# Filler matmuls on TensorE during the first trips of the attention pipeline, to keep its clock up

A Trainium2 kernel in raw Bass, reviewed for correctness before it was run.

## The reference

~~~python
import numpy as np
import jax
import jax.numpy as jnp
def _softmax(x, axis=-1):
    return jax.nn.softmax(x, axis=axis)
def _gelu(x):
    return jax.nn.gelu(x, approximate=True)
def _silu(x):
    return jax.nn.silu(x)
def _sigmoid(x):
    return jax.nn.sigmoid(x)
def _layernorm(x, axis=-1, eps=1e-05):
    m = jnp.mean(x, axis=axis, keepdims=True)
    v = jnp.var(x, axis=axis, keepdims=True)
    return (x - m) / jnp.sqrt(v + eps)
def _scatter_add(tgt, idx, src, axis=0):
    return tgt.at[idx].add(src)
def _segment_sum(src, seg, n):
    return jax.ops.segment_sum(src, seg, n)
kernel_name = 'mk_decoder_postln_d1_seqx_r8_d0281f'
def setup_inputs(seed: int=0):
    np.random.seed(seed)
    _w = jnp.asarray
    def _rec_inputs():
        import jax
        import jax.numpy as jnp
        _rk = jax.random.key(seed)
        x = 7.22e-05 + 1 * jax.random.normal(jax.random.fold_in(_rk, 1), (16, 128, 256), jnp.float32)
        _lenS = 128 - jax.random.randint(jax.random.fold_in(_rk, 7), (16,), 0, max(1, 128 // 4) + 1, jnp.int32)
        _lenS2 = 128 - jax.random.randint(jax.random.fold_in(_rk, 8), (16,), 0, max(1, 128 // 4) + 1, jnp.int32)
        _ctx_512P = jax.random.normal(jax.random.fold_in(_rk, 11), (16, 16, 64), jnp.float32)
        _ctx_512c = jax.random.dirichlet(jax.random.fold_in(_rk, 511), 0.3 * jnp.ones((16,), jnp.float32), (16, 128))
        _ctx_512t = jnp.einsum('bsk,bkd->bsd', _ctx_512c, _ctx_512P)
        _ctx_512t = _ctx_512t * jax.lax.rsqrt(jnp.mean(jnp.square(_ctx_512t)) + 1e-12) * 0.953939
        ctx_512 = -0.000514642 + 1.00011 * (_ctx_512t + 0.3 * jax.random.normal(jax.random.fold_in(_rk, 611), (16, 128, 64), jnp.float32))
        return (x, ctx_512)
    x, ctx_512 = _rec_inputs()
    def _L0_attn_setup():
        import jax, jax.numpy as jnp
        import numpy as np
        B, S, E, H = (2, 256, 256, 16)
        HD = E // H
        INIT_LAMBDA = 0.8
        def rope_cos_sin(seqlen, head_dim, dtype):
            inv = 1.0 / 10000.0 ** (jnp.arange(0, head_dim, 2, dtype=jnp.float32) / head_dim)
            ang = jnp.arange(seqlen, dtype=jnp.float32)[:, None] * inv[None, :]
            ang = jnp.concatenate([ang, ang], axis=-1)
            return (jnp.cos(ang).astype(dtype), jnp.sin(ang).astype(dtype))
        def apply_rope(x, cos, sin):
            d = x.shape[-1]
            x1, x2 = (x[..., :d // 2], x[..., d // 2:])
            rot = jnp.concatenate([-x2, x1], axis=-1)
            return x * cos + rot * sin
        key = jax.random.key(seed)
        ks = jax.random.split(key, 9)
        return {'x': jax.random.normal(ks[0], (B, S, E), jnp.float32), 'w_qkv': jax.random.normal(ks[1], (3 * E, E), jnp.float32) * 0.02, 'wo': jax.random.normal(ks[2], (E, E), jnp.float32) * 0.02, 'lambda_q1': jax.random.normal(ks[3], (HD,), jnp.float32) * 0.1, 'lambda_q2': jax.random.normal(ks[4], (HD,), jnp.float32) * 0.1, 'lambda_k1': jax.random.normal(ks[5], (HD,), jnp.float32) * 0.1, 'lambda_k2': jax.random.normal(ks[6], (HD,), jnp.float32) * 0.1, 'gamma': jnp.ones((E,), jnp.float32), 'beta': jnp.zeros((E,), jnp.float32)}
    _L0_attn_all = _L0_attn_setup()
    _L0_attn_in = {k: v for k, v in _L0_attn_all.items() if k in ('w_qkv', 'wo', 'lambda_q1', 'lambda_q2', 'lambda_k1', 'lambda_k2', 'gamma', 'beta')}
    del _L0_attn_all
    def _L0_xattn_setup():
        import jax, jax.numpy as jnp
        import numpy as np
        import math
        NUM_Q_HEADS = 32
        NUM_KV_HEADS = 8
        key = jax.random.key(seed)
        k1, k2, k3 = jax.random.split(key, 3)
        B, S, E = (2, 256, 256)
        kv_E = NUM_KV_HEADS * (E // NUM_Q_HEADS)
        q = jax.random.normal(k1, (B, S, E), dtype=jnp.float32)
        k = jax.random.normal(k2, (B, S, kv_E), dtype=jnp.float32)
        v = jax.random.normal(k3, (B, S, kv_E), dtype=jnp.float32)
        return {'q': q, 'k': k, 'v': v}
    _L0_xattn_all = _L0_xattn_setup()
    _L0_xattn_in = {k: v for k, v in _L0_xattn_all.items() if k in ()}
    del _L0_xattn_all
    def _L0_ffn_setup():
        import jax, jax.numpy as jnp
        import numpy as np
        E, TOPK, H, I, NSH = (8, 2, 256, 640, 2)
        B, S = (2, 128)
        key = jax.random.key(seed)
        ks = jax.random.split(key, 8)
        sc = 0.02
        return {'x': jax.random.normal(ks[0], (B, S, H), dtype=jnp.float32), 'w_router': jax.random.normal(ks[1], (E, H), dtype=jnp.float32), 'wg': jax.random.normal(ks[2], (E, I, H), dtype=jnp.float32) * sc, 'wu': jax.random.normal(ks[3], (E, I, H), dtype=jnp.float32) * sc, 'wd': jax.random.normal(ks[4], (E, H, I), dtype=jnp.float32) * sc, 'sg': jax.random.normal(ks[5], (NSH, I, H), dtype=jnp.float32) * sc, 'su': jax.random.normal(ks[6], (NSH, I, H), dtype=jnp.float32) * sc, 'sd': jax.random.normal(ks[7], (NSH, H, I), dtype=jnp.float32) * sc}
    _L0_ffn_all = _L0_ffn_setup()
    _L0_ffn_in = {k: v for k, v in _L0_ffn_all.items() if k in ('w_router', 'wg', 'wu', 'wd', 'sg', 'su', 'sd')}
    del _L0_ffn_all
    return {'x': x, 'ctx_512': ctx_512, 'L0_attn_w_qkv': _L0_attn_in['w_qkv'], 'L0_attn_wo': _L0_attn_in['wo'], 'L0_attn_lambda_q1': _L0_attn_in['lambda_q1'], 'L0_attn_lambda_q2': _L0_attn_in['lambda_q2'], 'L0_attn_lambda_k1': _L0_attn_in['lambda_k1'], 'L0_attn_lambda_k2': _L0_attn_in['lambda_k2'], 'L0_attn_gamma': _L0_attn_in['gamma'], 'L0_attn_beta': _L0_attn_in['beta'], 'L0_ffn_w_router': _L0_ffn_in['w_router'], 'L0_ffn_wg': _L0_ffn_in['wg'], 'L0_ffn_wu': _L0_ffn_in['wu'], 'L0_ffn_wd': _L0_ffn_in['wd'], 'L0_ffn_sg': _L0_ffn_in['sg'], 'L0_ffn_su': _L0_ffn_in['su'], 'L0_ffn_sd': _L0_ffn_in['sd']}
def reference(x, ctx_512, L0_attn_w_qkv, L0_attn_wo, L0_attn_lambda_q1, L0_attn_lambda_q2, L0_attn_lambda_k1, L0_attn_lambda_k2, L0_attn_gamma, L0_attn_beta, L0_ffn_w_router, L0_ffn_wg, L0_ffn_wu, L0_ffn_wd, L0_ffn_sg, L0_ffn_su, L0_ffn_sd):
    import jax
    import jax.numpy as jnp
    def _L0_attn_ref(x, w_qkv, wo, lambda_q1, lambda_q2, lambda_k1, lambda_k2, gamma, beta):
        import jax, jax.numpy as jnp
        import numpy as np
        B, S, E, H = (2, 256, 256, 16)
        HD = E // H
        INIT_LAMBDA = 0.8
        def rope_cos_sin(seqlen, head_dim, dtype):
            inv = 1.0 / 10000.0 ** (jnp.arange(0, head_dim, 2, dtype=jnp.float32) / head_dim)
            ang = jnp.arange(seqlen, dtype=jnp.float32)[:, None] * inv[None, :]
            ang = jnp.concatenate([ang, ang], axis=-1)
            return (jnp.cos(ang).astype(dtype), jnp.sin(ang).astype(dtype))
        def apply_rope(x, cos, sin):
            d = x.shape[-1]
            x1, x2 = (x[..., :d // 2], x[..., d // 2:])
            rot = jnp.concatenate([-x2, x1], axis=-1)
            return x * cos + rot * sin
        b, s, e = x.shape
        hd = e // H
        scaler = hd ** (-0.5)
        qkv = x @ w_qkv.T
        q, k, v = jnp.split(qkv, 3, axis=-1)
        to_heads = lambda t: t.reshape(b, s, H, hd).transpose(0, 2, 1, 3)
        q, k, v = (to_heads(q), to_heads(k), to_heads(v))
        cos, sin = rope_cos_sin(s, hd, x.dtype)
        q = apply_rope(q, cos, sin)
        k = apply_rope(k, cos, sin)
        q1, q2 = jnp.split(q, 2, axis=-1)
        k1, k2 = jnp.split(k, 2, axis=-1)
        lam = (jnp.exp(jnp.sum(lambda_q1 * lambda_k1)) - jnp.exp(jnp.sum(lambda_q2 * lambda_k2)) + INIT_LAMBDA).astype(x.dtype)
        add_mask = jnp.triu(jnp.ones((s, s), x.dtype), k=1)
        def sdpa(qh, kh):
            scores = jnp.einsum('bhqd,bhkd->bhqk', qh, kh) * scaler + add_mask
            p = jax.nn.softmax(scores, axis=-1)
            return jnp.einsum('bhqk,bhkd->bhqd', p, v)
        out = sdpa(q1, k1) - lam * sdpa(q2, k2)
        y = out.transpose(0, 2, 1, 3).reshape(b, e, s)
        yg = y.reshape(b, H, e // H * s)
        mean = jnp.mean(yg, axis=-1, keepdims=True)
        var = jnp.var(yg, axis=-1, keepdims=True)
        yn = ((yg - mean) * jax.lax.rsqrt(var + 1e-05)).reshape(b, e, s)
        yn = yn * gamma[None, :, None] + beta[None, :, None]
        y = (yn * (1.0 - INIT_LAMBDA)).reshape(b, s, e)
        return y @ wo.T
    def _L0_xattn_ref(q, k, v):
        import jax, jax.numpy as jnp
        import numpy as np
        import math
        NUM_Q_HEADS = 32
        NUM_KV_HEADS = 8
        B, S, E = q.shape
        H, KV = (NUM_Q_HEADS, NUM_KV_HEADS)
        D = E // H
        G = H // KV
        scale = math.sqrt(D)
        qh = q.reshape(B, S, KV, G, D).transpose(0, 2, 3, 1, 4)
        kh = k.reshape(B, S, KV, D).transpose(0, 2, 1, 3)
        vh = v.reshape(B, S, KV, D).transpose(0, 2, 1, 3)
        scores = jnp.einsum('bkgsd,bktd->bkgst', qh, kh) / scale
        weights = jax.nn.softmax(scores, axis=-1)
        out = jnp.einsum('bkgst,bktd->bkgsd', weights, vh)
        return out.transpose(0, 3, 1, 2, 4).reshape(B, S, E)
    def _L0_ffn_ref(x, w_router, wg, wu, wd, sg, su, sd):
        import jax, jax.numpy as jnp
        import numpy as np
        E, TOPK, H, I, NSH = (8, 2, 256, 640, 2)
        B, S = (2, 128)
        b, s, h = x.shape
        xt = x.reshape(-1, h)
        T = xt.shape[0]
        logits = jnp.einsum('th,eh->te', xt.astype(jnp.float32), w_router.astype(jnp.float32))
        scores = jax.nn.sigmoid(logits)
        topk_w, topk_i = jax.lax.top_k(scores, TOPK)
        topk_w = topk_w / jnp.sum(topk_w, axis=-1, keepdims=True)
        comb = jnp.zeros((T, E), dtype=xt.dtype)
        comb = comb.at[jnp.arange(T)[:, None], topk_i].add(topk_w.astype(xt.dtype))
        gate = jax.nn.silu(jnp.einsum('th,eih->tei', xt, wg))
        up = jnp.einsum('th,eih->tei', xt, wu)
        expert_out = jnp.einsum('tei,ehi->teh', gate * up, wd)
        out = jnp.einsum('te,teh->th', comb, expert_out)
        sgate = jax.nn.silu(jnp.einsum('th,jih->tji', xt, sg))
        sup = jnp.einsum('th,jih->tji', xt, su)
        out = out + jnp.einsum('tji,jhi->th', sgate * sup, sd)
        return out.reshape(b, s, h)
    x = _layernorm(x + _L0_attn_ref(x, L0_attn_w_qkv, L0_attn_wo, L0_attn_lambda_q1, L0_attn_lambda_q2, L0_attn_lambda_k1, L0_attn_lambda_k2, L0_attn_gamma, L0_attn_beta), axis=-1)
    x = _layernorm(x + _L0_xattn_ref(x, ctx_512, ctx_512), axis=-1)
    x = _layernorm(x + _L0_ffn_ref(x, L0_ffn_w_router, L0_ffn_wg, L0_ffn_wu, L0_ffn_wd, L0_ffn_sg, L0_ffn_su, L0_ffn_sd), axis=-1)
    return x
_drawn_inputs = setup_inputs
def setup_inputs(seed=0):
    import zlib
    import numpy as np
    out = dict(_drawn_inputs(seed))
    spreads = {'L0_attn_gamma': (1.0, 0.6), 'L0_attn_beta': (0.0, 0.8)}
    factors = {'L0_attn_lambda_q1': 21.755,
     'L0_attn_lambda_q2': 5.432,
     'L0_attn_lambda_k2': 4.435,
     'L0_ffn_w_router': 3.423,
     'L0_ffn_wg': 3.0,
     'L0_ffn_wu': 2.961,
     'L0_ffn_wd': 2.969}
    for name, (base, spread) in spreads.items():
        noise = np.random.default_rng([zlib.crc32(name.encode()), seed]).standard_normal(out[name].shape)
        drawn = base * np.exp(spread * noise) if base else spread * noise
        out[name] = jnp.asarray(drawn.astype(out[name].dtype))
    for name, factor in factors.items():
        out[name] = (out[name] * factor).astype(out[name].dtype)
    return out
~~~

## The kernel before

This version passed the check below.

Parts that the change does not touch are left out, as marked.

~~~python
from contextlib import ExitStack
import concourse.bass as bass
from concourse import mybir
F32 = mybir.dt.float32
F16 = mybir.dt.float16
ALU = mybir.AluOpType
ACT = mybir.ActivationFunctionType
AX = mybir.AxisListType
P = 128
B, S, E = 16, 128, 256
T = B * S
EC = E // P
HEADS = 16
KV, GRP = 8, 4
SUB, SD = 32, 8
CTX = KV * SD
SLOTS = 32
USED = 3 * SD
NC, NI = SUB // 4, 4
FILLS = 8
WSCALE = 256.0
INIT_LAMBDA = 0.8
LN_EPS = 1e-5
NE, NSH, TOPK, I = 8, 2, 2, 640
NX = NE + NSH
IC = I // P
PW = EC * I
HALVES = ((0, 3), (3, 5))
G = 4
NG, GT = B // G, G * P
STEPS = NSH * IC
TILES = T * TOPK // P + NE - 1
ROWS = TILES * P
RW = E + 2
XR = 4
LOADS = 8
RINGS = (
    (2, (("cm", 4, 2), ("cm", 4, 3), ("cm", 4, 4), ("cm", 4, 5), ("cm", 4, 6), ("cm", 4, 7), ("am", 1, 0),
         ("am", 1, 1), ("am", 1, 2), ("am", 1, 3), ("am", 1, 4), ("am", 1, 5), ("am", 1, 6), ("am", 1, 7),
         ("cm", 3, 0), ("cm", 3, 1))),
    (2, (("ae", 2, 0), ("ae", 2, 1), ("ae", 2, 2), ("ae", 2, 3), ("ae", 2, 4), ("ae", 2, 5), ("ae", 2, 6),
         ("ae", 2, 7), ("ce", 4, 0), ("ce", 4, 1), ("ce", 4, 2), ("ce", 4, 3), ("ce", 4, 4), ("ce", 4, 5),
         ("ce", 4, 6), ("ce", 4, 7))),
    (1, (("aqT", 1, 0), ("akT", 1, 0), ("v", 1, 0), ("xT", 0, 0), ("qk", 0, 0), ("are", 1, 0))),
    (1, (("rt", 7, 0), ("cre", 4, 0), ("x2T", 6, 0), ("ckT", 3, 0), ("cqT", 3, 0))),
    (1, (("apv0", 2, 0), ("abk0", 2, 0), ("cpv0", 4, 0), ("cbk0", 4, 0))),
    (1, (("yT", 3, 0), ("cbk1", 5, 0), ("out", 3, 0), ("apv1", 2, 0), ("abk1", 2, 0), ("gm", 2, 0), ("cpv1", 4, 0))),
)
ITERATIONS = B + 7
class Steps:
    def __init__(self, sem, n, b, k=0):
        self.sem, self.n, self.b, self.k = sem, n, b, k
    def mark(self, ins):
        self.k += 1
        assert self.k <= self.n
        ins.then_inc(self.sem, 1)
    def wait(self, eng):
        eng.wait_ge(self.sem, self.b * self.n + self.k)
class Turns:
    def __init__(self, rings, readers):
        self.readers, self.at, self.last = readers, {}, {}
        for size, names in rings:
            order = [(x, n - s, f) for n in range(ITERATIONS) for x, s, f in names if 0 <= n - s < B]
            for i, key in enumerate(order):
                self.at[key] = i
                self.last[key] = order[i - size] if i >= size else None
    def place(self, name, b, f=0):
        return self.at[name, b, f]
    def wait(self, pe, name, b, f=0):
        key = self.last[name, b, f]
        if key:
            sem, per = self.readers[key[0]]
            pe.wait_ge(sem, per * key[1] + (key[2] + 1 if per == FILLS else per))
class Attention:
    pass
def build(nc, a, out):
    ctx = ExitStack()
    sems = ExitStack()
    with sems, ctx:
        def sb(name, shape, dt=F32):
            return ctx.enter_context(nc.sbuf_tensor(name, shape, dt))
        def sem(name):
            return sems.enter_context(nc.semaphore(name))
        x_row = sb("x_row", [P, B, RW])
        x_all = x_row[:, :, 0:E]
        wst = sb("wst", [P, 2, PW])
        wsh = sb("wsh", [P, NSH, 3, 2, PW], F16)
        xin = sb("xin", [P, XR, RW])
        lg = sb("lg", [P, B, NE])
        id16, id32 = sb("id16", [P, P], F16), sb("id32", [P, P])
        mhalf, eps = sb("mhalf", [P, 1]), sb("eps", [P, 1])
        ps = ctx.enter_context(nc.psum_tensor("ps", [P, 8, 512], F32))
        top = ctx
        ctx = ExitStack()
        ctx_all = sb("ctx_all", [P, B, CTX])
        zero = sb("zero", [P, RW])
        wq_hi, wq_lo = sb("wq_hi", [P, EC, 3 * E], F16), sb("wq_lo", [P, EC, 3 * E], F16)
        wo_hi, wo_lo = sb("wo_hi", [P, EC, E], F16), sb("wo_lo", [P, EC, E], F16)
        wr_hi, wr_lo = sb("wr_hi", [P, EC, NE], F16), sb("wr_lo", [P, EC, NE], F16)
        wr_st = sb("wr_st", [P, EC, NE])
        cos, sin = sb("cos", [P, HEADS]), sb("sin", [P, HEADS])
        mask4 = sb("mask4", [P, P], F16)
        grp8 = sb("grp8", [P, P])
        gam, bet = sb("gam", [P, EC]), sb("bet", [P, EC])
        lam_in = sb("lam_in", [P, 4, HEADS])
        lam_pr, lam_s, lam = sb("lam_pr", [P, 2, HEADS]), sb("lam_s", [P, 2]), sb("lam", [P, 1])
        def attention_tiles(p, vheads):
            t = Attention()
            t.qs, t.ks = sb(p + "qs", [P, SUB, SLOTS], F16), sb(p + "ks", [P, SUB, SLOTS], F16)
            t.qm, t.qt, t.kt = (sb(p + n, [P, NC, P], F16) for n in ("qm", "qt", "kt"))
            t.v = sb(p + "v", [P, vheads, SLOTS])
            t.pt = sb(p + "pt", [P, FILLS, NI, P])
            t.ot = sb(p + "ot", [P, 2, 512])
            t.rd = sb(p + "rd", [P, SUB])
            t.t1, t.y = sb(p + "t1", [P, E]), sb(p + "y", [P, E])
            t.bn, t.mv = sb(p + "bn", [P, 6]), sb(p + "mv", [P, 2])
            t.ve, t.rstd, t.pad = sb(p + "ve", [P, 1]), sb(p + "rstd", [P, 1]), sb(p + "pad", [P, 1])
            t.m = ps[:, 6:8, :]
            t.s_qhi, t.s_khi, t.s_qlo, t.s_klo = sem(p + "qhi"), sem(p + "khi"), sem(p + "qlo"), sem(p + "klo")
            t.s_qT, t.s_kT, t.s_reT = sem(p + "qT"), sem(p + "kT"), sem(p + "reT")
            t.s_qm_in, t.s_kt_in, t.s_reqt = sem(p + "qm_in"), sem(p + "kt_in"), sem(p + "reqt")
            t.s_maxfill, t.s_maxed = sem(p + "maxfill"), sem(p + "maxed")
            t.s_expfill, t.s_exped = sem(p + "expfill"), sem(p + "exped")
            t.s_vin, t.s_pv, t.s_ot = sem(p + "vin"), sem(p + "pv"), [sem(p + "ot0"), sem(p + "ot1")]
            t.s_backT, t.s_rd, t.s_mix, t.s_y = sem(p + "backT"), sem(p + "rd"), sem(p + "mix"), sem(p + "y")
            t.s_bn, t.s_mv = sem(p + "bn"), sem(p + "mv")
            t.s_var, t.s_rstd_ok = sem(p + "var"), sem(p + "rstd_ok")
            return t
        x1_ready, x2_ready = sem("x1_ready"), sem("x2_ready")
        A = attention_tiles("a_", HEADS)
        C = attention_tiles("c_", KV)
        a_one, c_one, a_out = ps[:, 4, :], ps[:, 5, :], ps[:, 7, :]
        A.xt_hi, A.xt_lo = sb("a_xt_hi", [P, EC, P], F16), sb("a_xt_lo", [P, EC, P], F16)
        A.yt_hi, A.yt_lo = sb("a_yt_hi", [P, EC, P], F16), sb("a_yt_lo", [P, EC, P], F16)
        A.r1, A.rq = sb("a_r1", [P, 2 * E]), sb("a_rq", [P, 2 * E])
        A.t2, A.yn, A.y2 = sb("a_t2", [P, E]), sb("a_yn", [P, E]), sb("a_y2", [P, E])
        A.bn2, A.mv2 = sb("a_bn2", [P, 6]), sb("a_mv2", [P, 2])
        A.ge, A.g2, A.gw = sb("a_ge", [P, 2]), sb("a_g2", [P, 2]), sb("a_gw", [P, 4])
        A.gsc, A.gbi = sb("a_gsc", [P, EC]), sb("a_gbi", [P, EC])
        A.x2t_hi, A.x2t_lo = sb("a_x2t_hi", [P, EC, P], F16), sb("a_x2t_lo", [P, EC, P], F16)
        A.s_xT, A.s_xhi, A.s_xlo, A.s_qk, A.s_vp = (sem("a_" + n) for n in ("xT", "xhi", "xlo", "qk", "vp"))
        A.s_rdve, A.s_rope = sem("a_rdve"), sem("a_rope")
        A.s_ge, A.s_gavg, A.s_g2, A.s_gp, A.s_gs = (sem("a_" + n) for n in ("ge", "gavg", "g2", "gp", "gs"))
        A.s_yn, A.s_ynT, A.s_yhi, A.s_ylo, A.s_wo = (sem("a_" + n) for n in ("yn", "ynT", "yhi", "ylo", "wo"))
        A.s_add, A.s_bn2, A.s_mv2 = sem("a_add"), sem("a_bn2"), sem("a_mv2")
        A.s_x2T, A.s_x2hi, A.s_x2lo, A.s_lgm, A.s_lgc = (sem("a_" + n) for n in ("x2T", "x2hi", "x2lo", "lgm", "lgc"))
        s_const, s_id = sem("s_const"), sem("s_id")
        s_wq, s_w = sem("s_wq"), sem("s_w")
        s_whi = sem("s_whi")
        s_set, s_pset = sem("s_set"), sem("s_pset")
        s_lam, s_lam_exp = sem("s_lam"), sem("s_lam_exp")
        s_x, s_ctx = [sem(f"s_x{k}") for k in range(3)], sem("s_ctx")
        N_CONST = 9
        flat = wst[:].rearrange("p k n -> p (k n)")
        wq_st = flat[:, 0:EC * 3 * E].rearrange("p (c n) -> p c n", c=EC)
        wo_st = flat[:, EC * 3 * E:EC * 4 * E].rearrange("p (c n) -> p c n", c=EC)
        s_zero, s_rowno = sem("s_zero"), sem("s_rowno")
        s_wst = [sem("s_wst0"), sem("s_wst1")]
        s_xwhi, s_xwlo = sem("s_xwhi"), sem("s_xwlo")
        xs = nc.dram_tensor("xs", (ROWS, RW), F32, kind="Internal").ap()
        acc = nc.dram_tensor("acc", (P + T, E), F32, kind="Internal").ap()
# ... lines 162 to 185 left out
        def score_bank(t, kind, b, f):
            name = ("a" if t is A else "c") + kind
            return ps[:, (0 if kind == "m" else 2) + turns.place(name, b, f) % 2, :]
        attention = ctx.enter_context(ExitStack())
        block = attention.enter_context(nc.Block())
        @block.sync
        def _(sp):
            xv = a["x"].rearrange("(b p) c -> p b c", p=P)
            sp.dma_start(x_all[:, 0:1, :], xv[:, 0:1, :]).then_inc(s_x[0], 16)
            sp.dma_start(id32[:], a["id32"]).then_inc(s_id, 16)
            sp.dma_start(wq_st, a["wqkvT"].rearrange("(c p) n -> p c n", p=P)).then_inc(s_wq, 16)
            for dst, src in ((id16, "id16"), (cos, "cos"), (sin, "sin"), (mask4, "mask4"),
# ... lines 198 to 210 left out
            sp.dma_start(zero[:, E:E + 1], a["pad_row"]).then_inc(s_rowno, 16)
            sp.dma_start(x_row[:, :, E], a["acc_row"], allow_slow_non_contiguous=True).then_inc(s_rowno, 16)
            for k in range(2, NSH * 3):
                sp.wait_ge(s_xwlo, k - 1)
# ... lines 215 to 336 left out
        def _(act):
# ... lines 338 to 382 left out
            def qm_in(t, one, b):
                act.wait_ge(t.s_qT, b + 1)
                act.activation(t.qm[:].rearrange("p c n -> p (c n)"), one.bitcast(F16), ACT.Copy
                               ).then_inc(t.s_qm_in, 1)
            def kt_in(t, one, b):
                act.wait_ge(t.s_kT, b + 1)
                if b:
                    act.wait_ge(t.s_expfill, FILLS * b)
                act.activation(t.kt[:].rearrange("p c n -> p (c n)"), one.bitcast(F16), ACT.Copy
                               ).then_inc(t.s_kt_in, 1)
            def reqt_in(t, one, b):
                act.wait_ge(t.s_reT, b + 1)
                act.activation(t.qt[:].rearrange("p c n -> p (c n)"), one.bitcast(F16), ACT.Copy
                               ).then_inc(t.s_reqt, 1)
            def exp(t, b, f):
# ... lines 398 to 474 left out
        def _(dve):
# ... lines 476 to 515 left out
            def qm_in(t, one, b):
                dve.wait_ge(t.s_qT, b + 1)
                dve.tensor_copy(t.qm[:].rearrange("p c n -> p (c n)"), one.bitcast(F16)).then_inc(t.s_qm_in, 1)
            def kt_in(t, one, b):
                dve.wait_ge(t.s_kT, b + 1)
                if b:
                    dve.wait_ge(t.s_expfill, FILLS * b)
                dve.tensor_copy(t.kt[:].rearrange("p c n -> p (c n)"), one.bitcast(F16)).then_inc(t.s_kt_in, 1)
            def reqt_in(t, one, b):
                dve.wait_ge(t.s_reT, b + 1)
                dve.tensor_copy(t.qt[:].rearrange("p c n -> p (c n)"), one.bitcast(F16)).then_inc(t.s_reqt, 1)
            def largest(t, b, f):
                dve.wait_ge(t.s_maxfill, FILLS * b + f + 1)
                c = NI * (f // 4)
                dve.tensor_reduce(t.qs[:].rearrange("p (c i) s -> p c i s", i=NI)[:, c:c + 4, f % 4, USED],
                                  score_bank(t, "m", b, f).rearrange("p (j n) -> p j n", j=4), AX.X, ALU.max,
                                  negate=True).then_inc(t.s_maxed, 1)
            def mix_divide(b):
                dve.wait_ge(A.s_backT, 2 * b + 2)
# ... lines 535 to 676 left out
        def _(pe):
            pe.wait_ge(s_id, 16)
            def x_T(b):
# ... lines 680 to 682 left out
                for c in range(EC):
                    ins = pe.transpose(a_one[:, c * P:(c + 1) * P], x_all[:, b, c * P:(c + 1) * P], id32[:])
                ins.then_inc(A.s_xT, 1)
            def split_matmul(o, l_hi, l_lo, r_hi, r_lo, chunks):
# ... lines 687 to 701 left out
                turns.wait(pe, "v", b)
                split_matmul(a_one[:, 0:E], x_hi, x_lo, lambda c: wq_hi[:, c, 2 * E:],
                             lambda c: wq_lo[:, c, 2 * E:], EC).then_inc(A.s_vp, 1)
            def stack_T(src, one, s):
                s16 = src[:].rearrange("p (c i) s -> p c (i s)", i=NI)
                d16 = one.bitcast(F16)
                for c in range(NC):
                    ins = pe.transpose(d16[:, c * P:(c + 1) * P], s16[:, c, :], id16[:])
                ins.then_inc(s, 1)
            def stack_q(t, one, b):
                if t is A and b == 0:
                    pe.wait_ge(s_const, 16 * N_CONST)
                pe.wait_ge(t.s_qlo, b + 1)
                turns.wait(pe, "aqT" if t is A else "cqT", b)
                stack_T(t.qs, one, t.s_qT)
            def stack_k(t, one, b):
                pe.wait_ge(t.s_klo, b + 1)
                turns.wait(pe, "akT" if t is A else "ckT", b)
                stack_T(t.ks, one, t.s_kT)
            def restack(t, one, b):
                pe.wait_ge(t.s_maxed, FILLS * b + FILLS)
                turns.wait(pe, "are" if t is A else "cre", b)
                stack_T(t.qs, one, t.s_reT)
            def max_scores(t, b, f):
                if f == 0:
                    pe.wait_ge(t.s_qm_in, b + 1)
                    pe.wait_ge(t.s_kt_in, b + 1)
                turns.wait(pe, "am" if t is A else "cm", b, f)
                r = slice(SLOTS * (f % 4), SLOTS * (f % 4) + USED)
                for j in range(NI):
                    c = NI * (f // 4) + j
                    ins = pe.matmul(score_bank(t, "m", b, f)[:, j * P:(j + 1) * P], t.qm[r, c, :], t.kt[r, c, :],
                                    start=True, stop=True)
                ins.then_inc(t.s_maxfill, 1)
            def exp_scores(t, b, f):
                if f == 0:
                    pe.wait_ge(t.s_reqt, b + 1)
                turns.wait(pe, "ae" if t is A else "ce", b, f)
                o = score_bank(t, "e", b, f)
                if t is A:
                    pe.matmul(o.rearrange("p (j n) -> p j n", j=NI), id16[:],
                              mask4[:].unsqueeze(1).to_broadcast([P, NI, P]), start=True, stop=False,
                              skip_group_check=True)
                r = slice(SLOTS * (f % 4), SLOTS * (f % 4) + SLOTS)
                for j in range(NI):
                    c = NI * (f // 4) + j
                    ins = pe.matmul(o[:, j * P:(j + 1) * P], t.kt[r, c, :], t.qt[r, c, :],
                                    start=t is C, stop=True, skip_group_check=t is A)
                ins.then_inc(t.s_expfill, 1)
            def values_self(b, k):
                if k == 0:
                    pe.wait_ge(A.s_vin, b + 1)
                pe.wait_ge(A.s_exped, FILLS * b + 4 * (k + 1))
                turns.wait(pe, f"apv{k}", b)
                for a_ in range(2):
                    for g in range(4):
                        r = 4 * a_ + g
                        i0, j = 2 * (r % 2), r // 2
                        ins = pe.matmul(
                            A.m[32 * g:32 * g + 32, k, a_ * 256:(a_ + 1) * 256].rearrange(
                                "p (s n) -> p s n", s=2),
                            A.v[:, 8 * k + r, :], A.pt[:, 4 * k + i0:4 * k + i0 + 2, j, :],
                            start=True, stop=True)
                ins.then_inc(A.s_pv, 1)
            def values_cross(b, k):
                if k == 0:
                    pe.wait_ge(C.s_vin, b + 1)
                pe.wait_ge(C.s_exped, FILLS * b + 4 * (k + 1))
                turns.wait(pe, f"cpv{k}", b)
                for g in range(4):
                    ins = pe.matmul(
                        C.m[32 * g:32 * g + 32, k, :].rearrange("p (i n) -> p i n", i=4),
                        C.v[:, 4 * k + g, :], C.pt[:, 4 * k:4 * k + 4, g, :], start=True, stop=True)
                ins.then_inc(C.s_pv, 1)
            def back_T(t, b, k):
                pe.wait_ge(t.s_ot[k], b + 1)
                turns.wait(pe, ("abk" if t is A else "cbk") + str(k), b)
                for j in range(4):
                    ins = pe.transpose(t.m[:, k, j * P:(j + 1) * P], t.ot[:, k, j * P:(j + 1) * P], id32[:])
                ins.then_inc(t.s_backT, 1)
            def group_mean(b):
                pe.wait_ge(A.s_ge, 2 * b + 2)
                turns.wait(pe, "gm", b)
                pe.matmul(a_out[:, 0:2], grp8[:], A.ge[:], start=True, stop=True).then_inc(A.s_gavg, 1)
            def y_T(b):
                pe.wait_ge(A.s_yn, 2 * b + 2)
                turns.wait(pe, "yT", b)
                for c in range(EC):
                    ins = pe.transpose(a_out[:, c * P:(c + 1) * P], A.yn[:, c * P:(c + 1) * P], id32[:])
                ins.then_inc(A.s_ynT, 1)
            def out_project(b):
                if b == 0:
                    pe.wait_ge(s_set, 3)
                pe.wait_ge(A.s_ylo, b + 1)
                turns.wait(pe, "out", b)
                split_matmul(a_out[:, 0:E], lambda c: A.yt_hi[:, c, :], lambda c: A.yt_lo[:, c, :],
                             lambda c: wo_hi[:, c, :], lambda c: wo_lo[:, c, :], EC).then_inc(A.s_wo, 1)
            def x2_T(b):
                pe.wait_ge(x2_ready, b + 1)
                turns.wait(pe, "x2T", b)
                for c in range(EC):
                    ins = pe.transpose(c_one[:, c * P:(c + 1) * P], x_all[:, b, c * P:(c + 1) * P], id32[:])
                ins.then_inc(A.s_x2T, 1)
            def route(b):
                if b == 0:
                    pe.wait_ge(s_set, 4)
                pe.wait_ge(A.s_x2lo, b + 1)
                turns.wait(pe, "rt", b)
                split_matmul(c_one[:, E:E + NE], lambda c: A.x2t_hi[:, c, :], lambda c: A.x2t_lo[:, c, :],
                             lambda c: wr_hi[:, c, :], lambda c: wr_lo[:, c, :], EC).then_inc(A.s_lgm, 1)
            def body(n):
                if live(n - 2):
                    exp_scores(A, n - 2, 0)
                if live(n - 4):
                    max_scores(C, n - 4, 2)
                if live(n - 2):
                    exp_scores(A, n - 2, 1)
                if live(n - 4):
                    max_scores(C, n - 4, 3)
                if live(n - 7):
                    route(n - 7)
                if live(n - 2):
                    exp_scores(A, n - 2, 2)
                if live(n - 4):
                    max_scores(C, n - 4, 4)
                if live(n - 2):
                    exp_scores(A, n - 2, 3)
                if live(n - 4):
                    max_scores(C, n - 4, 5)
                if live(n - 3):
                    y_T(n - 3)
                if live(n - 1):
                    stack_q(A, a_one, n - 1)
                if live(n - 2):
                    exp_scores(A, n - 2, 4)
                if live(n - 4):
                    max_scores(C, n - 4, 6)
                    max_scores(C, n - 4, 7)
                if live(n - 2):
                    exp_scores(A, n - 2, 5)
                if live(n - 1):
                    stack_k(A, a_one, n - 1)
                if live(n - 5):
                    back_T(C, n - 5, 1)
                if live(n - 2):
                    exp_scores(A, n - 2, 6)
                    exp_scores(A, n - 2, 7)
                if live(n - 4):
                    restack(C, c_one, n - 4)
                if live(n - 3):
                    out_project(n - 3)
                if live(n - 1):
                    max_scores(A, n - 1, 0)
                    max_scores(A, n - 1, 1)
                if live(n - 2):
                    values_self(n - 2, 0)
                    values_self(n - 2, 1)
                if live(n - 4):
                    exp_scores(C, n - 4, 0)
                    exp_scores(C, n - 4, 1)
                if live(n - 1):
                    max_scores(A, n - 1, 2)
                    max_scores(A, n - 1, 3)
                    project_v(n - 1)
                if live(n - 2):
                    back_T(A, n - 2, 0)
                    back_T(A, n - 2, 1)
                if live(n - 4):
                    exp_scores(C, n - 4, 2)
                if live(n - 1):
                    max_scores(A, n - 1, 4)
                if live(n - 4):
                    exp_scores(C, n - 4, 3)
                if live(n - 1):
                    max_scores(A, n - 1, 5)
                if live(n - 6):
                    x2_T(n - 6)
                if live(n):
                    x_T(n)
                if live(n - 1):
                    max_scores(A, n - 1, 6)
                if live(n - 4):
                    exp_scores(C, n - 4, 4)
                    exp_scores(C, n - 4, 5)
                    values_cross(n - 4, 0)
                if live(n - 3):
                    stack_k(C, c_one, n - 3)
                if live(n - 4):
                    exp_scores(C, n - 4, 6)
                    exp_scores(C, n - 4, 7)
                if live(n - 1):
                    max_scores(A, n - 1, 7)
                if live(n):
                    project_qk(n)
                if live(n - 3):
                    stack_q(C, c_one, n - 3)
                if live(n - 2):
                    group_mean(n - 2)
                if live(n - 1):
                    restack(A, a_one, n - 1)
                if live(n - 4):
                    values_cross(n - 4, 1)
                if live(n - 3):
                    max_scores(C, n - 3, 0)
                    max_scores(C, n - 3, 1)
                if live(n - 4):
                    back_T(C, n - 4, 0)
            for n in range(ITERATIONS):
                body(n)
        attention.close()
        ctx.close()
        ctx = top
        experts(nc, a, out, ctx, sems, ps, x_all, x_row, wst, wsh, lg, id16, id32, xin, xs, acc,
                s_xwlo, load_piece, split_high, split_low)
def experts(nc, a, out, ctx, sems, ps, x_all, x_row, wst, wsh, lg, id16, id32, xin, xs, acc,
            s_xwlo, load_piece, split_high, split_low):
    def sb(name, shape, dt=F32):
        return ctx.enter_context(nc.sbuf_tensor(name, shape, dt))
    def sem(name):
        return sems.enter_context(nc.semaphore(name))
    U32, I32 = mybir.dt.uint32, mybir.dt.int32
    BE = B * NE
    wr = sb("wr", [P, NE * 3, 2, PW], F16)
    xg_hi, xg_lo = sb("xg_hi", [P, EC, GT], F16), sb("xg_lo", [P, EC, GT], F16)
    xr_hi, xr_lo = sb("xr_hi", [P, 2, EC, P], F16), sb("xr_lo", [P, 2, EC, P], F16)
    th = sb("th", [P, 2, GT])
    ht_hi, ht_lo = sb("ht_hi", [P, 2, GT], F16), sb("ht_lo", [P, 2, GT], F16)
    hs = sb("hs", [P, 2, I], F16)
    ht = sb("ht", [P, IC, 2, P], F16)
    y_sb = sb("y_sb", [P, 2, E])
    rev, reset, tile_rows = sb("rev", [P, NE]), sb("reset", [P, BE]), sb("tile_rows", [P, T // P])
    before, tile_no = sb("before", [P, NE, NE]), sb("tile_no", [P, TILES])
    nought = sb("nought", [P, P], F16)
    above, ones = sb("above", [P, P], F16), sb("ones", [P, P], F16)
    early = [y_sb[:].rearrange("p k c -> p (k c)"), hs[:].bitcast(F32).rearrange("p k c -> p (k c)")]
    sg, key = sb("sg", [P, B, NE]), early[1][:, 0:BE].rearrange("p (b e) -> p b e", e=NE)
    oh = [sb("oh0", [P, B, NE]), sb("oh1", [P, B, NE])]
    top, kmax = [sb("top0", [P, B]), sb("top1", [P, B])], sb("kmax", [P, B])
    den, wgt = sb("den", [P, B]), [sb("wgt0", [P, B]), sb("wgt1", [P, B])]
    hits = sb("hits", [P, NE, B], F16)
    incl, slot = (early[1][:, k * BE:(k + 1) * BE].rearrange("p (e b) -> p e b", b=B) for k in (1, 2))
    te, off, end = sb("te", [P, NE]), sb("off", [P, NE]), sb("end", [P, NE])
    cmp1 = early[1][:, 3 * BE:3 * BE + NE * T // P].rearrange("p (e t) -> p e t", e=NE)
    cmp2 = early[0][:, 0:NE * NE].rearrange("p (e f) -> p e f", e=NE)
    cmp3 = early[0][:, NE * NE:NE * NE + TILES * NE].rearrange("p (t e) -> p t e", e=NE)
    slf = sb("slf", [P, B])
    sl = [sb("sl0", [P, B], U32), sb("sl1", [P, B], U32)]
    tef, tei = sb("tef", [P, TILES]), sb("tei", [P, TILES], I32)
    bn, mv = sb("e_bn", [P, B, 6]), sb("e_mv", [P, B, 2])
    BL = B // LOADS
    ve, rs, mr, mh = sb("e_ve", [P, BL]), sb("e_rs", [P, B]), sb("e_mr", [P, B]), sb("e_mh", [P, BL])
    gate, up = ps[:, 0:2, :], ps[:, 2:4, :]
    def pair(g):
        return 4 + 2 * (g % 2)
    def sums(g):
        return ps[:, pair(g):pair(g) + 2, :].rearrange("p k (t c) -> p (k t) c", c=E)
    def turned_x(g):
        return ps[:, pair(g):pair(g) + 2, :]
    yr = ps[:, 4, 0:E]
    htp = [ps[:, 5 + 2 * k, :].bitcast(F16)[:, 0:(c1 - c0) * 2 * P] for k, (c0, c1) in enumerate(HALVES)]
    xrp = ps[:, 6, 0:E]
    rank, total = ps[:, 7, 0:BE], ps[:, 7, 256:256 + BE]
    f_const, f_dve, f_nought = sem("f_const"), sem("f_dve"), sem("f_nought")
    f_neg, f_exp, f_hits, f_rank, f_slots, f_tiles = (
        sem("f_neg"), sem("f_exp"), sem("f_hits"), sem("f_rank"), sem("f_slots"), sem("f_tiles"))
    f_scat = [sem(f"f_scat{g}") for g in range(NG)]
    f_wcol, f_wgt, f_init = sem("f_wcol"), sem("f_wgt"), sem("f_init")
    f_gT, f_ghi, f_glo = sem("f_gT"), sem("f_ghi"), sem("f_glo")
    f_xin = [sem(f"f_xin{k}") for k in range(XR)]
    f_xT, f_xhi, f_xlo = sem("f_xT"), sem("f_xhi"), sem("f_xlo")
    f_up = sem("f_up")
    f_th, f_act, f_hid = sem("f_th"), sem("f_act"), sem("f_hid")
    f_hhi, f_hlo = sem("f_hhi"), sem("f_hlo")
    f_hT, f_hTin = sem("f_hT"), [sem("f_hTin0"), sem("f_hTin1")]
    f_gdown, f_gy = sem("f_gdown"), sem("f_gy")
    f_down, f_y = sem("f_down"), sem("f_y")
    f_acc = sem("f_acc")
    c_mh, c_var, c_ve, c_rs, c_mr, c_nmr, c_n, c_out = (sem("w_" + n_) for n_ in (
        "mh", "var", "ve", "rs", "mr", "nmr", "n", "out"))
    c_ld = [sem(f"w_ld{k}") for k in range(LOADS)]
    N_CONST = 7
    EG = NG - 1
    HR = STEPS * EG
    HL = HR + 2 * TILES
    PPG = NE * 3 // EG
    SPREAD_FROM, NORM_FROM = 3, 4
    ADD_AT, TURN_AT = STEPS - 4, STEPS - 3
    first_piece = lambda g: STEPS - PPG if g == 0 else 0
    def routed_tiles(eng, unit):
        for k in range(TILES):
            unit(k, 0, 0, k)
    with nc.Block() as block:
        @block.sync
        def _(sp):
            for dst, src in ((rev, "rev"), (reset, "reset"), (tile_rows, "tile_rows"), (before, "before"),
                             (tile_no, "tile_no"), (above, "above"), (ones, "ones")):
                sp.dma_start(dst[:], a[src]).then_inc(f_const, 16)
            xsv = xs.rearrange("(n p) c -> n p c", p=P)
            rows = acc[P:P + T, :].rearrange("(b p) c -> p b c", p=P)
            def piece(q, s):
                sp.wait_ge(s_xwlo, NSH * 3 + q - 1)
                load_piece(sp, q, s)
            def first_sum(g):
                sp.wait_ge(f_gy, 2 * g + 2)
                sp.dma_start(rows[:, G * g:G * g + G, :], x_all[:, G * g:G * g + G, :]).then_inc(f_init, 16)
            sp.dma_start(rows[:, G * EG:, :], x_all[:, G * EG:, :]).then_inc(f_init, 16)
            for g in range(EG):
                for s in range(PPG):
                    piece(PPG * g + s, s)
                if g:
                    first_sum(g - 1)
# ... lines 1013 to 1146 left out
        def _(dve):
# ... lines 1148 to 1223 left out
            def add_group(g):
                dve.wait_ge(f_gdown, g + 1)
                dve.wait_ge(f_scat[g], 16 * TOPK * G)
                for t in range(2):
                    xa = x_all[:, G * g + 2 * t:G * g + 2 * t + 2, :]
                    dve.scalar_tensor_tensor(out=xa, in0=ps[:, pair(g) + t, :].rearrange("p (b c) -> p b c", c=E),
                                             scalar=1.0 / WSCALE, in1=xa, op0=ALU.mult, op1=ALU.add
                                             ).then_inc(f_gy, 1)
# ... lines 1232 to 1249 left out
            def routing(s):
                if s == 0:
                    scores()
                    choose(0)
                elif s == 1:
                    choose(1)
                elif s == 2:
                    weights_of_choices()
                elif s == 4:
                    ranks()
                elif s == 5:
                    offsets()
                elif s == 6:
                    slots()
                elif s == 7:
                    tile_experts()
            dve.tensor_scalar(sg[:], lg[:], -87.0, None, ALU.max).then_inc(f_neg, 1)
# ... lines 1267 to 1310 left out
        def _(pe):
            def group_T(g):
                for t in range(G):
                    for c in range(EC):
                        ins = pe.transpose(turned_x(g)[:, c, t * P:(t + 1) * P], x_all[:, G * g + t, c * P:(c + 1) * P],
                                           id32[:])
                ins.then_inc(f_gT, 1)
            def split_products(o, ls, rs_, first=True, last=True):
                n, m = 0, 3 * len(ls)
                for l, r in zip(ls, rs_):
# ... lines 1321 to 1337 left out
            def group_down(g, h, s):
                e, j, p = s // IC, s % IC, s % 2
                if s == 0:
                    for k in range(G // 2):
                        pe.matmul(ps[:, pair(g) + k, :].rearrange("p (j n) -> p j n", n=P), nought[:],
                                  nought[:].unsqueeze(1).to_broadcast([P, 512 // P, P]),
                                  start=True, stop=False, skip_group_check=True)
                pe.wait_ge(f_hlo, h + 1)
                for t in range(G):
# ... lines 1347 to 1352 left out
            def group(g, rank_at=None):
                for s in range(STEPS):
                    h = STEPS * g + s
                    group_up(g, h, s)
                    if s == rank_at:
                        pe.wait_ge(f_const, 16 * N_CONST)
                        pe.wait_ge(f_hits, 1)
                        hf = hits[:].rearrange("p e b -> p (e b)")
                        pe.matmul(rank, above[:], hf, start=True, stop=True)
                        pe.matmul(total, ones[:], hf, start=True, stop=True).then_inc(f_rank, 1)
                    if s:
                        group_down(g, h - 1, s - 1)
                    elif g:
                        group_down(g - 1, h - 1, STEPS - 1)
                    if s == TURN_AT:
# ... lines 1368 to 1370 left out
            def x_T(n):
                pe.wait_ge(f_xin[n % XR], 16 * (n // XR + 1))
                for c in range(EC):
                    ins = pe.transpose(xrp[:, c * P:(c + 1) * P], xin[:, n % XR, c * P:(c + 1) * P], id32[:])
                ins.then_inc(f_xT, 1)
            def tile_up(n, k, half, w):
# ... lines 1377 to 1438 left out
def constants():
# ... lines 1440 to 1446 left out
    return {
# ... lines 1448 to 1450 left out
        "id16": np.eye(P, dtype=np.float16),
        "id32": np.eye(P, dtype=np.float32),
        "grp8": np.where(n[:, None] // 8 == n[None, :] // 8, 0.125, 0.0).astype(np.float32),
        "mhalf": np.full((P, 1), -0.5, np.float32),
        **{k: np.ascontiguousarray(np.broadcast_to(v, (P,) + v.shape)) for k, v in {
            "rev": np.arange(NE, 0, -1).astype(np.float32),
            "reset": np.tile(np.where(np.arange(B) == 0, 0.0, 1.0), NE).astype(np.float32),
# ... lines 1458 to 1466 left out
def kernel(**inputs):
# ... lines 1468 to 1471 left out
    arrays = {
# ... lines 1473 to 1479 left out
        "lams": np.tile(np.concatenate([g("L0_attn_lambda_" + n) for n in ("q1", "k1", "q2", "k2")]), (P, 1)),
# ... lines 1481 to 1487 left out
    aps = {n: nc.dram_tensor("in_" + n, v.shape, mybir.dt.from_np(v.dtype), kind="ExternalInput").ap()
           for n, v in arrays.items()}
    out = nc.dram_tensor("out", (T, E), F32, kind="ExternalOutput").ap()
# ... lines 1491 to 1494 left out
~~~

## The change

While the pipeline fills, in trips 0 to 4, TensorE has idle gaps long enough for its activity monitor to leave or drop it at half clock. The change fills those gaps with dummy fp16 matmuls, `keep_warm(k)`, which use the already loaded `id32` viewed as fp16 for both operands. They write the last 240 columns of PSUM bank 5, and nothing reads the result. The counts per place follow the expected gaps, and steady-state trips get no filler.

~~~diff
--- before.py
+++ after.py
@@ -46,8 +46,9 @@
     (1, (("apv0", 2, 0), ("abk0", 2, 0), ("cpv0", 4, 0), ("cbk0", 4, 0))),
     (1, (("yT", 3, 0), ("cbk1", 5, 0), ("out", 3, 0), ("apv1", 2, 0), ("abk1", 2, 0), ("gm", 2, 0), ("cpv1", 4, 0))),
 )
 ITERATIONS = B + 7
+WARM = 240
 class Steps:
     def __init__(self, sem, n, b, k=0):
         self.sem, self.n, self.b, self.k = sem, n, b, k
     def mark(self, ins):
@@ -808,23 +809,33 @@
                 pe.wait_ge(A.s_x2lo, b + 1)
                 turns.wait(pe, "rt", b)
                 split_matmul(c_one[:, E:E + NE], lambda c: A.x2t_hi[:, c, :], lambda c: A.x2t_lo[:, c, :],
                              lambda c: wr_hi[:, c, :], lambda c: wr_lo[:, c, :], EC).then_inc(A.s_lgm, 1)
+            warm_in = id32[:].bitcast(F16)
+            def keep_warm(k):
+                for _ in range(k):
+                    pe.matmul(ps[:, 5, 512 - WARM:], warm_in[:, 0:P], warm_in[:, 0:WARM], start=True, stop=True)
             def body(n):
                 if live(n - 2):
                     exp_scores(A, n - 2, 0)
                 if live(n - 4):
                     max_scores(C, n - 4, 2)
+                if n in (2, 3):
+                    keep_warm(1)
                 if live(n - 2):
                     exp_scores(A, n - 2, 1)
                 if live(n - 4):
                     max_scores(C, n - 4, 3)
+                if n in (2, 3):
+                    keep_warm(2)
                 if live(n - 7):
                     route(n - 7)
                 if live(n - 2):
                     exp_scores(A, n - 2, 2)
                 if live(n - 4):
                     max_scores(C, n - 4, 4)
+                if n in (2, 3):
+                    keep_warm(2)
                 if live(n - 2):
                     exp_scores(A, n - 2, 3)
                 if live(n - 4):
                     max_scores(C, n - 4, 5)
@@ -836,24 +847,34 @@
                     exp_scores(A, n - 2, 4)
                 if live(n - 4):
                     max_scores(C, n - 4, 6)
                     max_scores(C, n - 4, 7)
+                if n == 1:
+                    keep_warm(6)
+                elif n in (2, 3):
+                    keep_warm(2)
                 if live(n - 2):
                     exp_scores(A, n - 2, 5)
                 if live(n - 1):
                     stack_k(A, a_one, n - 1)
                 if live(n - 5):
                     back_T(C, n - 5, 1)
+                if n in (2, 3):
+                    keep_warm(2)
                 if live(n - 2):
                     exp_scores(A, n - 2, 6)
                     exp_scores(A, n - 2, 7)
                 if live(n - 4):
                     restack(C, c_one, n - 4)
                 if live(n - 3):
                     out_project(n - 3)
+                if n == 1:
+                    keep_warm(8)
                 if live(n - 1):
                     max_scores(A, n - 1, 0)
                     max_scores(A, n - 1, 1)
+                if n == 1:
+                    keep_warm(4)
                 if live(n - 2):
                     values_self(n - 2, 0)
                     values_self(n - 2, 1)
                 if live(n - 4):
@@ -861,8 +882,10 @@
                     exp_scores(C, n - 4, 1)
                 if live(n - 1):
                     max_scores(A, n - 1, 2)
                     max_scores(A, n - 1, 3)
+                    if n == 1:
+                        keep_warm(4)
                     project_v(n - 1)
                 if live(n - 2):
                     back_T(A, n - 2, 0)
                     back_T(A, n - 2, 1)
@@ -877,8 +900,10 @@
                 if live(n - 6):
                     x2_T(n - 6)
                 if live(n):
                     x_T(n)
+                if n == 0:
+                    keep_warm(26)
                 if live(n - 1):
                     max_scores(A, n - 1, 6)
                 if live(n - 4):
                     exp_scores(C, n - 4, 4)
@@ -892,14 +917,20 @@
                 if live(n - 1):
                     max_scores(A, n - 1, 7)
                 if live(n):
                     project_qk(n)
+                if n == 0:
+                    keep_warm(36)
                 if live(n - 3):
                     stack_q(C, c_one, n - 3)
                 if live(n - 2):
                     group_mean(n - 2)
+                if 1 <= n < 5:
+                    keep_warm(8)
                 if live(n - 1):
                     restack(A, a_one, n - 1)
+                if 1 <= n < 5:
+                    keep_warm(8)
                 if live(n - 4):
                     values_cross(n - 4, 1)
                 if live(n - 3):
                     max_scores(C, n - 3, 0)
~~~

## The check

The check is the build for the chip, then a run in the instruction-level simulator with its race detector on. The run must end, and the outputs must be finite and agree with the reference within bounds. The ways it can end:

A. it passes
B. a data race: two accesses to the same memory (SBUF, PSUM or DRAM) that nothing orders, a PSUM bank conflict among them
C. a semaphore race: a wait that different increments can meet, or an increment or clear that is not ordered with a wait and can change what the wait sees
D. deadlock or hang: instructions wait on each other for ever, whether the build finds the cycle, the simulator stops, or the run times out
E. NaN or inf turns up in an output or on the way
F. wrong values: finite, but they differ from the reference by more than the check allows
G. a read of memory that was never written or still holds another tile's data, or an access out of bounds
H. the build refuses the kernel: no space, an operand or instruction that the hardware rules do not allow, or a check of the builder such as low-precision accumulation
I. the chip stops the program with an error

## The review, before the run

**What is added.** `keep_warm` issues `pe.matmul(ps[:, 5, 512 - WARM:], ...)` with no wait and no increment. Semaphore counts are unchanged, so every existing wait has the arithmetic it had before. What is new is unsynchronised writes to bank 5, fp32 columns 272 to 511.

**Operands (safe).**
- `id32` is ordered by `pe.wait_ge(s_id, 16)` at the head of the PE block.
- Viewed as fp16 it is [128, 256], so `0:P` and `0:WARM` are in range.
- 1.0f is 0x3F800000, which gives halves of 0 and 1.875. No NaN or inf arises.
- The output is 240 fp32 columns inside one bank, and `start=True, stop=True` leaves no group open.

**Who owns bank 5.** `c_one = ps[:, 5, :]` is shared by `rt`, `cre`, `x2T`, `ckT` and `cqT` through a ring of size 1.
- `x2T` uses columns 0 to 255 and `rt` uses 256 to 263. Both miss 272 onward, and they start only at n = 6 and n = 7.
- The three stack transposes differ. `stack_T` runs `for c in range(NC)` with NC = SUB // 4 = 8, writing 8 × 128 = 1024 fp16 values. That is all 512 fp32 columns.
- `qm_in`, `kt_in` and `reqt_in` read the whole of `one.bitcast(F16)`. The filler columns therefore cover fp16 columns 544 to 1023, most of chunk 4 and all of chunks 5 to 7.

**Trip by trip.**
- n = 0, 1, 2: no cross-attention stage is live (`stack_k(C, ...)` and `stack_q(C, ...)` need n ≥ 3). Bank 5 has no other user, so this is safe.
- n = 3, the fillers before `stack_k(C, c_one, 0)`: still no earlier user. Later PE writes follow in PE order, so this is safe.
- n = 3, tail: `stack_k(C, c_one, 0)` fills the bank. `stack_q(C, c_one, 0)` waits through `turns.wait` for `kt_in`, then refills it. Next come `group_mean(1)`, `keep_warm(8)`, `restack(A, ...)` and `keep_warm(8)`. Only afterwards does `max_scores(C, 0, 0)` wait on `t.s_qm_in`.
- n = 4, tail: the same with b = 1, because the guard is `1 <= n < 5`.

**The doubtful place.** After `stack_q` increments `C.s_qT`, `qm_in(C)` on ScalarE or VectorE starts reading all of bank 5. The first filler needs that read finished, but `keep_warm` does not wait on `C.s_qm_in`, and the ring's `Turns` does not know about these writes.

The only waits between are those of `group_mean`: `A.s_ge`, and the previous reader of bank 7. They order the read only if hidden engine code places `qm_in(C, n - 3)` before the `ge` chain of A. That would make `group_mean` stall for a copy of a transpose issued just before it, which is an unlikely arrangement. `restack(A)` waits on `A.s_maxed` and the readers of `qk`. These could cover the second filler, but not the first.

Timing gives no shelter. Eight 240-column matmuls take about 0.8 µs warm and 1.6 µs cold, and they start while a 1024-element copy is still running. The Trainium skill's PSUM page says that two engines on one bank and quadrant at the same time collide, a read against a TensorE write included.

**Would values show it?** Probably not. `qm` feeds only `max_scores`, whose maximum is a softmax shift that later cancels. The filler product is finite: 3.516 on odd diagonal entries and zero elsewhere, so a clobbered `qm` gives a poor but finite shift. A comparison of outputs could miss it, whereas the race detector should not.

**Other checks.** Later trips have no filler. At n = 5, `restack(C, 1)` still waits for the `qm_in` of b = 1. No wait was added, so no new cycle is possible. The SBUF footprint is unchanged.

**Least trusted:** the two `if 1 <= n < 5: keep_warm(8)` places at n = 3 and n = 4, the first above all.

A 11%, B 80%, C 1%, D 1%, E 1%, F 4%, G 1%, H 1%, I 0%.

Forecast: B.

## The result

The version failed with a data race.

~~~text
PsumBankConflict: PSUM bank conflict (core 0): Activation READ(ps) and the earlier PE WRITE(ps) both use PSUM bank 5, partitions 0-31, and nothing orders them: the earlier instruction is PE instruction #506 and engine Activation is only synchronized with PE instructions through #497. Two engines may not access one 2048-byte PSUM bank within the same 32-partition quadrant at the same time, reads included and whether or not their bytes overlap (here partitions 0-127 on PE and 0-127 on Activation): the bank is one single-ported RAM per partition and the hardware does not arbitrate. On trn2 the NEFF runs to completion and NRT reports TRAINIUM_NC_ERROR_TYPE_PSUM_COLLISION (NRT_EXEC_COMPLETED_WITH_ERR, code 1004), a colliding read can return corrupted data and a colliding Activation or DVE write is mostly dropped; measured for every pairing of a PE write, an Activation read or write and a DVE read or write in one block, clean across quadrants and across banks. Order the two with a semaphore wait, or put them on different banks. (neuron-cc's scheduler fences such pairs, in a pass concourse does not run; Tile serializes the accesses to each PSUM bank.)
Prior Instruction I-3990 :  PE Matmult out=[dt.float32@ps_set+2832:[[4096, 128], [1, 240]]] in=[dt.float16@id32_set:[[256, 128], [1, 240]], dt.float16@id32_set:[[256, 128], [1, 128]]] start_tensor_calc=True stop_tensor_calc=True tile_size=(128, 128) tile_position=(0, 0) 
Current Instruction I-942 : ACT Activation wait:S[c_qT]>=1 out=[dt.float16@c_qm_set:[[1024, 128], [1, 1024]]] in=[dt.float16@ps_set+5120:[[8192, 128], [1, 1024]], 0, 1, 0] func=ActivationFunctionType.Copy  update:S[c_qm_in]++1
~~~

## The repair

A later version passed the same check. Against the failing version:

~~~diff
--- before.py
+++ after.py
@@ -918,23 +918,23 @@
                     max_scores(A, n - 1, 7)
                 if live(n):
                     project_qk(n)
                 if n == 0:
                     keep_warm(36)
                 if live(n - 3):
                     stack_q(C, c_one, n - 3)
                 if live(n - 2):
                     group_mean(n - 2)
-                if 1 <= n < 5:
+                if 1 <= n < 3:
                     keep_warm(8)
                 if live(n - 1):
                     restack(A, a_one, n - 1)
-                if 1 <= n < 5:
+                if 1 <= n < 3:
                     keep_warm(8)
                 if live(n - 4):
                     values_cross(n - 4, 1)
                 if live(n - 3):
                     max_scores(C, n - 3, 0)
                     max_scores(C, n - 3, 1)
                 if live(n - 4):
                     back_T(C, n - 4, 0)
             for n in range(ITERATIONS):
~~~

## Which parts matter

Each of these was run through the same check:

- only the part of the repair at lines 927 to 927 (from `if 1 <= n < 5:`) of the failing version: failed with a data race ("PsumBankConflict: PSUM bank conflict (core 0): PE WRITE(ps) and the earlier Activation READ(ps) both use PSUM bank 5, partitions 0-31, and nothing orders them: the earlier instruction is Activation instruction #52 and engine PE is only synchronized with Activation instructions through #51. Two engines may not access one 2048-byte PSUM bank within the same 32-partition quadrant at the same time, reads included and whether or not their bytes overlap (here partitions 0-127 on Activation and 0-127 on PE): the bank is one single-ported RAM per partition and t")
- only the part of the repair at lines 931 to 931 (from `if 1 <= n < 5:`) of the failing version: failed with a data race, as before

## Why

**The fault.** `keep_warm` writes PSUM bank 5 with `pe.matmul(ps[:, 5, 512 - WARM:], ...)`, with no wait before it and no increment after it. Bank 5 is also `c_one`, the landing place of the cross-attention stack transposes. From trip n = 3 on, the two places guarded by `if 1 <= n < 5:` come after `stack_q(C, c_one, n - 3)` in PE order.

`stack_T` writes eight chunks of 128 fp16 values, which is the whole bank. It then increments `C.s_qT`. `qm_in` waits only on `act.wait_ge(t.s_qT, b + 1)` and reads all 1024 values. Meanwhile PE moves on to `group_mean`, and then to the fillers. Nothing in `keep_warm` waits for `C.s_qm_in`. The `Turns` table does not list these writes either, so the size-1 ring makes no wait for them.

**The message matches this.**
- The PE output starts at fp32 element 2832 = 5 × 512 + 272, with 240 columns: the filler.
- The ScalarE input starts at fp16 element 5120, the start of bank 5. It has 1024 elements and goes to `c_qm`.
- `wait:S[c_qT]>=1` means b = 0, so n = 3.
- ScalarE is synchronised with PE through #497, and the filler is #506. If #497 is the last transpose of `stack_q` and waits are not counted, one `group_mean` matmul and eight fillers give exactly 506. That would be the last of the first eight. The message does not name the place itself.

The byte ranges overlap as well. Filler columns 272 to 511 are fp16 columns 544 to 1023 of the query transposes.

**The repair.** Both guards become `1 <= n < 3`. In trips 1 and 2 no cross-attention stage is live (`live(n - 3)` is false), so bank 5 has no other user. This cures the fault, because the conflicting writes no longer exist. In trips 3 and 4 the tail simply has no filler.

Both edited lines are needed, and the runs of parts decide it:
- With only line 927 changed, the second filler still races. Its PE write follows ScalarE read #52, while PE is synchronised only through #51. The waits inside `restack(A, ...)` therefore do not cover that read.
- With only line 931 changed, the check again reports a data race, so the first filler is enough by itself.

The other fillers of n = 3, before `stack_k(C, c_one, 0)`, stay in the passing version. They come before the first cross-attention user of the bank and are not at fault.

**Not settled.** No run separates n = 3 from n = 4. By the code the tail of n = 4 has the same order with b = 1 (not run). The message of the line-927 run does not say which trip it met. By elimination its read is a `qm_in` of C: the `kt_in` read should be ordered by the ring wait in `stack_q`, though the reader table is left out. Whether the outputs would have differed is not shown. A wait on `C.s_qm_in` for b + 1 before the tail fillers of trips 3 and 4 should also order the pair, at the cost of a stall (not run). Such a wait before the first filler would also come before `restack(A, ...)`, so it needs a check that the ScalarE order, left out above, does not place this `qm_in` behind work that waits for that restack.

## On a chip

Yes, it can do harm. The Trainium skill's PSUM page says that a TensorE write and a ScalarE read on one bank and quadrant at the same time raise `PSUM_COLLISION` (status 1004) and that such reads return wrong data. By the code, a filler that lands before the copy also overwrites part of the query transposes; whether the two meet in time on a given run is not shown.

## The review in hindsight

The review was right. The deciding step was "`keep_warm` does not wait on `C.s_qm_in`, and the ring's `Turns` does not know about these writes". It came after laying out the n = 3 tail in PE order and seeing that `stack_T` fills all of bank 5, so that filler columns 272 to 511 are not spare. It named the first `if 1 <= n < 5:` place as the worst, and the count of PE instructions in the message fits that.

One remark was left open: the waits of `restack(A)` "could cover the second filler". The run with only line 927 changed shows that they do not. The semaphore values behind those waits are set partly in lines left out above, so the hedge was reasonable. The review kept both places in its list, and both had to change.

## What to carry to other kernels

When dummy work is added for speed, treat its output as a real write: list every user of that PSUM bank, trip by trip, and find the wait that orders the dummy against each reader and against each write by another engine. Columns that nobody seems to use do not help, because the bank and quadrant is the unit of conflict. A ring table or similar bookkeeping makes waits for the writes entered in it; a write left out gets no wait of its own. In a software pipeline, check the trip at which each stage goes live: here a filler that was safe in trips 1 and 2 raced in trip 3.
